# A change to a kernel

A Trainium2 kernel in Tile for eight cores. Each change is traced through the code before it is run; then its result is given, and at the end why.

## The inputs

From the reference program:

~~~python
kernel_name = 'mk_decoder_preln_d1_seqx_r4_ddf99a'
~~~

The reference program's inputs, by name, type and shape, before any split over the cores:

~~~text
x: bfloat16 [16, 256, 256]
ctx_1024: bfloat16 [16, 256, 256]
L0_attn_w_qkv: bfloat16 [256, 768]
L0_attn_w_out: bfloat16 [256, 256]
L0_xattn_igate_kernel: bfloat16 [768, 4]
L0_xattn_igate_bias: bfloat16 [4]
L0_xattn_fgate_kernel: bfloat16 [768, 4]
L0_xattn_fgate_bias: bfloat16 [4]
L0_xattn_outnorm_scale: bfloat16 [256]
L0_ffn_centroids: bfloat16 [16, 256]
L0_ffn_expert_biases: bfloat16 [16]
L0_ffn_Wr: bfloat16 [16, 256, 256]
L0_ffn_br: bfloat16 [16, 256]
L0_ffn_Ws: bfloat16 [2, 256, 256]
L0_ffn_bs: bfloat16 [2, 256]
~~~

## The kernel

This version passes the check below. Parts that the changes do not touch are left out, as marked.

~~~python
import ml_dtypes
import numpy as np
import concourse.bass as bass
import concourse.tile as tile
from concourse import mybir
F32 = mybir.dt.float32
BF16 = mybir.dt.bfloat16
ALU = mybir.AluOpType
ACT = mybir.ActivationFunctionType
# ... lines 10 to 15 stand in the diff
        "x": (core, None, None),
        "ctx_1024": (core, None, None),
        "L0_ffn_Wr": (core, None, None),
    }
def _tables():
    inv = (1.0 / np.float32(10000.0) ** (np.arange(0, 16, 2, dtype=np.float32) / np.float32(16))).astype(np.float32)
    freqs = np.outer(np.arange(256, dtype=np.float32), inv).astype(np.float32)
    ct = np.repeat(np.cos(freqs), 2, axis=1)
    st = np.repeat(np.sin(freqs), 2, axis=1)
    st[:, 0::2] *= -1.0
# ... lines 26 to 38 stand in the diff
    ca = np.concatenate([ident, perm], axis=1).astype(ml_dtypes.bfloat16)
    cb = np.concatenate([mnat, mnat, mtr, mtr, cenb, ntri, -np.ones((128, 128)), hcol], axis=1).astype(ml_dtypes.bfloat16)
    return cs.astype(np.float32), nid, ca, cb
def kernel(tc, ins, outs):
# ... lines 43 to 50 left out
    V, S, G, T = nc.vector, nc.scalar, nc.gpsimd, nc.tensor
    cs_np, nid_np, ca_np, cb_np = _tables()
    d_cs = nc.inline_tensor(cs_np, name="c_cs")
    d_nid = nc.inline_tensor(nid_np, name="c_nid")
# ... lines 55 to 65 stand in the diff
        wq_sb = C.tile([P, 2, 768], BF16, name="wq_sb")
        nc.scalar.dma_start(out=wq_sb[:], in_=wqkv.rearrange("(c p) n -> p c n", p=P))
        ca = C.tile([P, 256], BF16, name="ca")
        nc.sync.dma_start(out=ca[:], in_=d_ca[:])
        S.preload_act_table_set("natural_log_exp_and_others")
        cst = C.tile([P, 256], F32, name="cst")
        nc.sync.dma_start(out=cst[:], in_=d_cs[:])
        nc.sync.dma_start(out=x_sb[:, 2:4, :], in_=xv[:, 2:4, :])
        wr_sb = C.tile([P, 2, 2, 256], BF16, name="wr_sb")
# ... lines 75 to 86 stand in the diff
        gbrow = C.tile([1, 8], BF16, name="gbrow")
        nc.sync.dma_start(out=gbrow[:, 0:4], in_=bfg.rearrange("(o h) -> o h", o=1))
        nc.sync.dma_start(out=gbrow[:, 4:8], in_=big_.rearrange("(o h) -> o h", o=1))
# ... lines 90 to 99 left out
        bss = C.tile([2, 256], BF16, name="bss")
        nc.sync.dma_start(out=bss[:], in_=bs[:, :])
# ... lines 102 to 108 stand in the diff
        one_c = C.tile([P, 1], F32, name="one_c")
        V.memset(one_c[:], 1.0)
        ones_row = C.tile([1, 256], BF16, name="ones_row")
# ... lines 112 to 134 stand in the diff
            pw = mm_tile([P, 512])
            for _ in range(n):
                T.matmul(pw[:, 0:cols], lhsT=junk[:, 0:128], rhs=junk[:, 0:cols], start=True, stop=True)
        g4s, ngs = [], []
        for t in range(4):
            g4 = C.tile([P, 4, 32], BF16, name=f"g4{t}")
            G.memset(g4[:].rearrange("p b c -> p (b c)").bitcast(F32), 0.0)
            g4s.append(g4)
        m2f = []
        for t in range(4):
            m = C.tile([P, 8], F32, name=f"m2f{t}")
            G.memset(m[:], 3.0e38)
            m2f.append(m)
        def rstd_of(src_tiles, n, tag):
            mv = W.tile([P, n, 2], F32, name=f"mv{tag}", tag=f"mv{tag}")
            sts = []
            for s in src_tiles:
                st = W.tile([P, 6], F32, name="bnst", tag="bnst", bufs=4)
# ... lines 153 to 163 left out
        def wprep(e):
            pt = tr_tile([P, 2, 256])
            for dc in range(2):
                for oc in range(2):
                    T.transpose(pt[:, dc, oc * 128 : oc * 128 + 128], wr_sb[:, e, oc, dc * 128 : dc * 128 + 128], ident)
            V.tensor_copy(out=wrt_my[:, e, :, :], in_=pt[:])
            if e == 0:
                return
            with tc.collective(replica_groups=[list(range(8))], shared_outs=[wrt[:]], sems=1) as cc:
                (recv,) = cc.sems
                inc = cc.remote_dma_broadcast_einops(
                    wrt[:], wrt_my[:].rearrange("p e c o -> p (e c o)"), remote_sem=recv, repeat="R p f -> S p R f"
                )
                cc.wait_inc(recv, inc, acquire=[wrt[:]])
        wpad = C.tile([P, 2, 32, 32], BF16, name="wpad")
        wqh = wq_sb[:, :, 0:512].rearrange("p c (h d) -> p c h d", d=16)
        def pad_weights(hs, copy):
            copy(out=wpad[:, :, hs, 0:16], in_=wqh[:, :, hs, :])
            for r in range(2):
                copy(out=wpad[:, :, hs, 16 + r : 32 : 2], in_=wqh[:, :, hs, 1 - r : 16 : 2])
        xnT = C.tile([P, 2, 512], BF16, name="xnT")
        kT = C.tile([P, 2, 4, 256], BF16, name="kT")
        qT1 = C.tile([P, 2, 4, 256], BF16, name="qT1")
        x1 = C.tile([P, 4, 256], F32, name="x1")
        x2 = C.tile([P, 4, 256], F32, name="x2")
        oscb = C.tile([P, 256], BF16, name="oscb")
        ctxT = C.tile([P, 2, 512], BF16, name="ctxT")
        wsT = C.tile([P, 2, 256], BF16, name="wsT")
        cenT = C.tile([P, 2, 16], BF16, name="cenT")
        wg8 = C.tile([P, 4, 8], BF16, name="wg8")
        def front_stats(b):
            return rstd_of([x_sb[:, t, :] for t in (2 * b, 2 * b + 1)], 2, "a")
        def normed(src, b, mv_rs):
            mv, rs = mv_rs
            xns = []
            for i in range(2):
                xn = W.tile([P, 256], BF16, name="xn", tag="xn", bufs=4)
# ... lines 201 to 212 stand in the diff
            gs = slice(2 * g2, 2 * g2 + 2)
            hb, dst = ((0, qcss[b][:, gs, :]), (16, kT[:, b, gs, :]))[side]
            pp = mm_tile([P, 2, 256])
            for k in range(2):
                h0 = hb + 8 * g2 + 4 * k
                for c in range(2):
                    T.matmul(
                        pp[:, k, :],
                        lhsT=wpad[:, c, h0 : h0 + 4, :].rearrange("p h d -> p (h d)"),
                        rhs=xnT[:, c, b * 256 : b * 256 + 256],
                        start=c == 0,
# ... lines 224 to 234 stand in the diff
                t = 2 * b + i
                for c in range(2):
                    T.matmul(pv[:, i, :], lhsT=xnT[:, c, t * 128 : t * 128 + 128], rhs=wq_sb[:, c, 512:768], start=c == 0, stop=c == 1)
            for i in range(2):
                S.copy(out=vaug[:, b, :, i, :, 0:16], in_=pv[:, i, :].rearrange("p (g h d) -> p g h d", g=4, h=4))
# ... lines 240 to 245 stand in the diff
                T.matmul(ps[:, jj, 0:256], lhsT=kT[r, b, g, 0:128], rhs=qT1[r, b, g, :], start=True, stop=True)
                T.matmul(ps[:, jj, 256:384], lhsT=kT[r, b, g, 128:256], rhs=qT1[r, b, g, 128:256], start=True, stop=True)
            return ps
        def probs(ps):
            pT = W.tile([P, 2, 512], BF16, name="pT", tag="pT", bufs=4)
            S.activation(out=pT[:, :, 0:384], in_=ps[:, :, 0:384], func=ACT.Exp, scale=0.25)
            dg = pT[:].rearrange("p j (a m) -> p j a m", a=2)[:, :, :, 0:128]
            G.affine_select(out=dg, in_=dg, pattern=[[0, 2], [0, 2], [1, 128]], compare_op=ALU.is_ge, fill=0.0, base=0, channel_multiplier=-1)
            return pT
        ria = C.tile([P, 2, 2, 16], F32, name="ria")
        on = C.tile([P, 2, 2, 2, 2, 64], BF16, name="on")
        oaccs = {}
        def pv_step(b, s_, pT):
            if s_ % 4 == 0:
                oaccs[b] = mm_tile([P, 2, 2, 4, 17])
            oacc = oaccs[b]
            g, jp = divmod(s_, 2)
            g2 = g % 2
# ... lines 264 to 268 left out
            if s_ % 4 == 3:
                ov = oacc[:].rearrange("p i g h d -> p (i g h) d")
# ... lines 271 to 279 left out
        def out_tr(b, i, copy):
            pt = tr_tile([P, 2, 128])
            for c in range(2):
                T.transpose(pt[:, c, :], on[:, b, c, i].rearrange("p g f -> p (g f)"), ident)
            oTs[b, i] = W.tile([P, 2, 128], BF16, name="oT", tag="oT", bufs=4)
            copy(out=oTs[b, i][:], in_=pt[:])
        def out_proj(b, i):
            t = 2 * b + i
            pa = mm_tile([P, 256])
# ... lines 289 to 315 stand in the diff
                    V.tensor_reduce(out=nm[:, 0:1], in_=sn[:, 0:128], axis=AX.X, op=ALU.max, negate=True)
                    V.tensor_reduce(out=nm[:, 1:2], in_=sn[:, 128:384], axis=AX.X, op=ALU.max, negate=True)
                    V.tensor_scalar(out=nm[:], in0=nm[:], scalar1=0.25, scalar2=None, op0=ALU.mult)
                    pb = W.tile([P, 384], BF16, name="pb", tag="pb", bufs=1)
                    S.activation(out=pb[:, 0:128], in_=sn[:, 0:128], func=ACT.Exp, scale=0.25, bias=nm[:, 0:1])
                    S.activation(out=pb[:, 128:384], in_=sn[:, 128:384], func=ACT.Exp, scale=0.25, bias=nm[:, 1:2])
                    pt = tr_tile([P, 384])
                    for k in range(3):
                        T.transpose(pt[:, 128 * k : 128 * k + 128], pb[:, 128 * k : 128 * k + 128], ident)
                    pT = W.tile([P, 384], BF16, name="pTr", tag="pTr", bufs=1)
                    V.tensor_copy(out=pT[:], in_=pt[:])
                    v0, v1 = va[:, 0, h, :], va[:, 1, h, :]
# ... lines 328 to 352 stand in the diff
            for k in range(2):
                T.transpose(pm[:, k, :], mx[:, k : k + 1], ident)
            m2 = W.tile([1, 2], F32, name="m2", tag="m2")
            V.tensor_reduce(out=m2[:, 0:1], in_=pm[:, 0, :], axis=AX.X, op=ALU.max)
            V.tensor_reduce(out=m2[:, 1:2], in_=pm[:, 1, :], axis=AX.X, op=ALU.min)
            lo = W.tile([1, 1], F32, name="lo", tag="lo")
            V.tensor_scalar(out=lo[:], in0=m2[:, 1:2], scalar1=1e-25, scalar2=None, op0=ALU.is_lt)
            fl = W.tile([1, 1], mybir.dt.int32, name="fl", tag="fl")
            V.scalar_tensor_tensor(out=fl[:], in0=m2[:, 0:1], scalar=1e15, in1=lo[:], op0=ALU.is_gt, op1=ALU.max)
            return fl
        def prep_ctxT(b):
            pt = tr_tile([P, 2, 256])
            for i in range(2):
                for c in range(2):
                    T.transpose(pt[:, c, i * 128 : i * 128 + 128], ctx_sb[:, 2 * b + i, c * 128 : c * 128 + 128], ident)
            V.tensor_copy(out=ctxT[:, :, b * 256 : b * 256 + 256], in_=pt[:])
        def prep_vc(b, copy):
            pv = mm_tile([P, 2, 256])
            for i in range(2):
                for c in range(2):
                    tk = slice((2 * b + i) * 128, (2 * b + i) * 128 + 128)
                    T.matmul(pv[:, i, c * 128 : c * 128 + 128], lhsT=ctxT[:, c, tk], rhs=cenb, start=True, stop=True)
            copy(out=vc[:, 2 * b : 2 * b + 2, :, :], in_=pv[:].rearrange("p i (h d) -> p i h d", d=64))
        def prep_gw():
# ... lines 377 to 385 stand in the diff
            po = mm_tile([P, 256])
            T.matmul(po[:], lhsT=ones_row[:, 0:128], rhs=osc_row[:], start=True, stop=True)
            V.tensor_copy(out=oscb[:], in_=po[:])
            pt = tr_tile([P, 2, 256])
            for dc in range(2):
                for oc in range(2):
                    T.transpose(pt[:, dc, oc * 128 : oc * 128 + 128], wsm[:, oc, dc * 128 : dc * 128 + 128], ident)
            V.tensor_scalar(out=wsT[:], in0=pt[:], scalar1=0.5, scalar2=None, op0=ALU.mult)
            pt = tr_tile([P, 2, 16])
            for c in range(2):
                T.transpose(pt[:, c, :], cen_sb[:, c * 128 : c * 128 + 128], ident[0:16, 0:16])
            V.tensor_copy(out=cenT[:], in_=pt[:])
# ... lines 398 to 476 stand in the diff
            o = b * 256
            qT = qTs[b]
            r = slice(64 * (h % 2), 64 * (h % 2) + 64)
            hp = h // 2
            pk = PB.tile([P, 384], F32, name="pk", tag="h", bufs=4)
            T.matmul(pk[:, 0:256], lhsT=ctxT[r, hp, o : o + 128], rhs=qT[r, hp, :], start=True, stop=True)
            T.matmul(pk[:, 256:384], lhsT=ctxT[r, hp, o + 128 : o + 256], rhs=qT[r, hp, 128:256], start=True, stop=True)
# ... lines 484 to 496 stand in the diff
            V.tensor_tensor(out=cm[:], in0=qks[:, hb, :], in1=D[:, 0:384], op=ALU.mult)
            return cm
        def values(b, h, cm):
            t0, t1_ = 2 * b, 2 * b + 1
# ... lines 501 to 507 stand in the diff
            T.matmul(cv[:, 1, h, :], lhsT=cm[:, 256:384], rhs=vc[:, t1_, h, :], start=False, stop=True)
            T.matmul(dn[:, 1, h : h + 1], lhsT=cm[:, 128:256], rhs=ones_col[:], start=True, stop=False)
            T.matmul(dn[:, 1, h : h + 1], lhsT=cm[:, 256:384], rhs=ones_col[:], start=False, stop=True)
# ... lines 511 to 524 stand in the diff
            V.reciprocal(out=r[:], in_=den[:])
            for i in range(2):
                V.tensor_reduce(out=ss[:, i], in_=sq[:, i], axis=AX.X, op=ALU.add)
            V.tensor_tensor(out=ss[:], in0=ss[:], in1=r[:], op=ALU.mult)
            V.tensor_tensor(out=ss[:], in0=ss[:], in1=r[:], op=ALU.mult)
            S.activation(out=ss[:], in_=ss[:], func=ACT.Ln, scale=1.0 / 64, bias=eps[:])
            S.activation(out=ss[:], in_=ss[:], func=ACT.Exp, scale=-0.5)
            V.tensor_tensor(out=r[:], in0=r[:], in1=ss[:], op=ALU.mult)
            nm = W.tile([P, 2, 4, 64], BF16, name="nm", tag="nm")
            for i, t in enumerate(Ts):
                V.tensor_tensor(out=nm[:, i], in0=cv[:, i], in1=r[:, i].unsqueeze(2).to_broadcast([P, 4, 64]), op=ALU.mult)
                nv = nm[:, i].rearrange("p h d -> p (h d)")
                V.tensor_tensor(out=nv, in0=nv, in1=oscb[:], op=ALU.mult)
                V.tensor_tensor(out=x2[:, t, :], in0=nv, in1=x1[:, t, :], op=ALU.add)
# ... lines 539 to 541 left out
        def moe_u(t):
            mv, rs = rstd_of([x2[:, t, :]], 1, "c")
            ub = W.tile([P, 256], BF16, name="ub", tag="ub")
            V.tensor_scalar(out=ub[:], in0=x2[:, t, :], scalar1=mv[:, 0, 0:1], scalar2=rs[:], op0=ALU.subtract, op1=ALU.mult)
            s1 = W.tile([P, 2], F32, name="s1", tag="s1")
            G.tensor_scalar(out=s1[:, 0:1], in0=rs[:], scalar1=1.0, scalar2=None, op0=ALU.add)
            G.tensor_tensor(out=s1[:, 1:2], in0=rs[:], in1=mv[:, 0, 0:1], op=ALU.mult)
            xu = W.tile([P, 256], F32, name="xu", tag="xu")
            G.tensor_scalar(out=xu[:], in0=x2[:, t, :], scalar1=s1[:, 0:1], scalar2=s1[:, 1:2], op0=ALU.mult, op1=ALU.subtract)
            pt = tr_tile([P, 2, 128])
            for c in range(2):
                T.transpose(pt[:, c, :], ub[:, c * 128 : c * 128 + 128], ident)
            uT = W.tile([P, 2, 128], BF16, name="uT", tag="uT")
            S.copy(out=uT[:], in_=pt[:])
            ms[t] = [uT, xu]
        def moe_route(t):
            uT, _ = ms[t]
            g4 = g4s[t]
            pr = mm_tile([P, 16])
# ... lines 561 to 615 left out
        def moe_out(t):
            xu, po = ms[t][1], ms[t][3]
            V.tensor_tensor(out=osb[:, t, :], in0=po[:], in1=xu[:], op=ALU.add)
        def gather(t):
            with tc.collective(replica_groups=[list(range(8))], shared_outs=[oall[:, t]], sems=1) as cc:
                (recv,) = cc.sems
                inc = cc.remote_dma_broadcast_einops(oall[:, t], osb[:, t, :], remote_sem=recv, repeat="R p f -> S p R f")
                cc.wait_inc(recv, inc, acquire=[oall[:, t]])
            b, i = divmod(t, 2)
# ... lines 625 to 669 stand in the diff
                for k, sb in enumerate(steps):
                    pTs.append(probs(pend[k]))
                    if k + 2 < 16:
                        pend.append(scores(PA, *steps[k + 2]))
                    if k > 0:
# ... lines 675 to 718 stand in the diff
                    moe_gu(PB, 0, k)
                moe_base(0)
# ... lines 721 to 723 left out
                for t in range(4):
                    if t + 1 < 4:
                        moe_gu(PB, t + 1, 0)
                        moe_gu(PB, t + 1, 1)
# ... lines 728 to 744 left out
~~~

## The check

Each version is built for the chip and then run in the instruction-level simulator with its race detector on. The run must end, and the outputs must be finite and agree with the reference within bounds. A version can fail by a data race, a semaphore race, a deadlock, NaN or inf, wrong values, a read of memory that it has not written, or a refusal by the build. The simulator fills memory that was never written with NaN and refuses most reads of bytes that still belong to an earlier tile. Tile gives a tile its slot at its first write; tiles of one tag take their slots in the order in which the code first writes them, while other ready work may be reordered; a deadlock over slots is found when the kernel is built.

## Change 1, to the kernel above

~~~diff
--- before.py
+++ after.py
@@ -10,6 +10,7 @@
 AX = mybir.AxisListType
 P = 128
 BIG = 1.0e30
+WARM_S = 2
 def input_shard_spec():
     core = ("core_a", "core_b", "hbm")
     return {
@@ -26,13 +27,13 @@
     cs = np.tile(np.concatenate([ct.T, st.T], axis=0), (4, 1))
     i = np.arange(128)
     ntri = np.where(i[:, None] <= i[None, :], -1.0, 0.0)
-    nid = -np.eye(8, dtype=np.float32)
+    nid = -np.eye(4, dtype=np.float32)
     ident = np.eye(128, dtype=np.float32)
     perm = ((i[:, None] // 32 == i[None, :] // 32) & (i[:, None] % 16 == i[None, :] % 16)).astype(np.float32)
     mnat = np.where(i[None, :] <= i[:, None], 0.0, -BIG)
     mtr = np.where(i[None, :] >= i[:, None], 0.0, -BIG)
-    hcol = np.zeros((128, 8), np.float32)
-    for h in range(8):
+    hcol = np.zeros((128, 4), np.float32)
+    for h in range(4):
         for j in range(2):
             hcol[32 * j + h, h] = 1.0
     cenb = ident - (i[:, None] // 64 == i[None, :] // 64) / 64.0
@@ -55,11 +56,10 @@
     d_ca = nc.inline_tensor(ca_np, name="c_ca")
     d_cb = nc.inline_tensor(cb_np, name="c_cb")
     with tc.sbuf_pool(name="cst", bufs=1) as C, tc.sbuf_pool(name="wk", bufs=2) as W, tc.psum_pool(name="ps", bufs=4) as PS:
-        bank = [PS, "g"]
         def tr_tile(shape, dt=BF16):
-            return bank[0].tile(shape, dt, name="tr", tag=bank[1], bufs=4)
+            return PS.tile(shape, dt, name="tr", tag="g", bufs=4)
         def mm_tile(shape):
-            return bank[0].tile(shape, F32, name="mm", tag=bank[1], bufs=4)
+            return PS.tile(shape, F32, name="mm", tag="g", bufs=4)
         x_sb = C.tile([P, 4, 256], BF16, name="x_sb")
         xv = x.rearrange("b (t p) d -> p (b t) d", p=P)
         nc.sync.dma_start(out=x_sb[:, 0:2, :], in_=xv[:, 0:2, :])
@@ -75,12 +75,12 @@
         nc.sync.dma_start(out=wr_sb[:], in_=Wr.rearrange("e (c p) d -> p e c d", p=P))
         ctx_sb = C.tile([P, 4, 256], BF16, name="ctx_sb")
         nc.sync.dma_start(out=ctx_sb[:], in_=ctx.rearrange("b (t p) d -> p (b t) d", p=P))
-        cb = C.tile([P, 904], BF16, name="cb")
+        cb = C.tile([P, 900], BF16, name="cb")
         nc.sync.dma_start(out=cb[:], in_=d_cb[:])
         wo_sb = C.tile([P, 2, 256], BF16, name="wo_sb")
         nc.sync.dma_start(out=wo_sb[:], in_=wout.rearrange("(c p) n -> p c n", p=P))
-        nid8 = C.tile([8, 8], F32, name="nid8")
-        nc.sync.dma_start(out=nid8[:], in_=d_nid[:])
+        nid4 = C.tile([4, 4], F32, name="nid4")
+        nc.sync.dma_start(out=nid4[:], in_=d_nid[:])
         wg_sb = C.tile([P, 6, 2, 4], BF16, name="wg_sb")
         nc.sync.dma_start(out=wg_sb[:, :, 0, :], in_=wfg.rearrange("(c p) n -> p c n", p=P))
         nc.sync.dma_start(out=wg_sb[:, :, 1, :], in_=wig.rearrange("(c p) n -> p c n", p=P))
@@ -102,7 +102,7 @@
         ident, perm = ca[:, 0:128], ca[:, 128:256]
         mnat2 = cb[:, 0:256].rearrange("p (a m) -> p a m", a=2)
         mtr2 = cb[:, 256:512].rearrange("p (a m) -> p a m", a=2)
-        cenb, hcol = cb[:, 512:640], cb[:, 896:904]
+        cenb, hcol = cb[:, 512:640], cb[:, 896:900]
         ntri2, ntri, nones = cb[:, 640:896], cb[:, 640:768], cb[:, 768:896]
         eps = C.tile([P, 1], F32, name="eps")
         V.memset(eps[:], 1e-5)
@@ -112,23 +112,19 @@
         G.memset(ones_row[:], 1.0)
         half_row = C.tile([2, 128], BF16, name="half_row")
         G.memset(half_row[:], 0.5)
-        onesf = C.tile([8, 256], F32, name="onesf")
+        onesf = C.tile([4, 256], F32, name="onesf")
         G.memset(onesf[:], 1.0)
         vaug = C.tile([P, 2, 4, 2, 4, 17], BF16, name="vaug")
         G.memset(vaug[:].rearrange("p b g i h d -> p (b g i h) d")[:, :, 16:17], 1.0)
         vc = C.tile([P, 4, 4, 64], BF16, name="vc")
         ones_col = C.tile([P, 1], BF16, name="ones_col")
         V.memset(ones_col[:], 1.0)
-        mr = C.tile([P, 256], BF16, name="mr")
-        G.memset(mr[:].bitcast(F32), 0.0)
-        lfh = C.tile([P, 2, 20], BF16, name="lfh")
-        G.memset(lfh[:].rearrange("p a b -> p (a b)").bitcast(F32), 0.0)
-        lfl = C.tile([P, 2, 20], BF16, name="lfl")
-        G.memset(lfl[:].rearrange("p a b -> p (a b)").bitcast(F32), 0.0)
-        wgi = C.tile([P, 4, 2, 8], BF16, name="wgi")
-        G.memset(wgi[:].rearrange("p a b c -> p (a b c)").bitcast(F32), 0.0)
-        gbi = C.tile([1, 2, 8], BF16, name="gbi")
-        G.memset(gbi[:].rearrange("p a b -> p (a b)").bitcast(F32), 0.0)
+        mrs = []
+        for b in range(2):
+            mr = C.tile([P, 256], BF16, name=f"mr{b}")
+            G.memset(mr[:].bitcast(F32), 0.0)
+            mrs.append(mr)
+        gb2 = C.tile([1, 2, 8], BF16, name="gb2")
         junk = C.tile([P, 512], BF16, name="junk")
         V.memset(junk[:].bitcast(F32), 0.0)
         def warm(n, cols=512):
@@ -201,12 +197,12 @@
                 V.tensor_scalar(out=xn[:], in0=src[:, 2 * b + i, :], scalar1=mv[:, i, 0:1], scalar2=rs[:, i : i + 1], op0=ALU.subtract, op1=ALU.mult)
                 xns.append(xn)
             return xns
-        def front_tr(b, xns):
+        def front_tr(b, xns, copy):
             pt = tr_tile([P, 2, 256])
             for i in range(2):
                 for c in range(2):
                     T.transpose(pt[:, c, i * 128 : i * 128 + 128], xns[i][:, c * 128 : c * 128 + 128], ident)
-            S.copy(out=xnT[:, :, b * 256 : b * 256 + 256], in_=pt[:])
+            copy(out=xnT[:, :, b * 256 : b * 256 + 256], in_=pt[:])
         qcss = [C.tile([P, 4, 256], BF16, name=f"qcs{b}") for b in range(2)]
         def front_qk(b, g2, side):
             csb = cst[:].unsqueeze(1).to_broadcast([P, 2, 256])
@@ -224,11 +220,11 @@
                         stop=c == 1,
                     )
             V.tensor_tensor(out=dst, in0=pp[:], in1=csb, op=ALU.mult)
-        def front_perm(b, g2):
+        def front_perm(b, g2, copy):
             pr = mm_tile([P, 2, 256])
             for k in range(2):
                 T.matmul(pr[:, k, :], lhsT=perm, rhs=qcss[b][:, 2 * g2 + k, :], start=True, stop=True)
-            S.copy(out=qT1[:, b, 2 * g2 : 2 * g2 + 2, :], in_=pr[:])
+            copy(out=qT1[:, b, 2 * g2 : 2 * g2 + 2, :], in_=pr[:])
         def front_v(b):
             pv = mm_tile([P, 2, 256])
             for i in range(2):
@@ -240,6 +236,8 @@
         def scores(PA, b, s_):
             g, jp = divmod(s_, 2)
             ps = PA.tile([P, 2, 512], F32, name="sc", tag="sc", bufs=2)
+            for jj in range(WARM_S):
+                T.matmul(ps[:, jj, 384:512], lhsT=junk[:, 0:128], rhs=junk[:, 0:128], start=True, stop=True)
             for jj in range(2):
                 j = 2 * jp + jj
                 r = slice(32 * j, 32 * j + 32)
@@ -289,27 +287,28 @@
             for c in range(2):
                 T.matmul(pa[:], lhsT=oTs[b, i][:, c, :], rhs=wo_sb[:, c, :], start=c == 0, stop=c == 1)
             V.tensor_tensor(out=x1[:, t, :], in0=pa[:], in1=x_sb[:, t, :], op=ALU.add)
-        def redo():
+        def redo(b):
             kf = kT[:].rearrange("p b g t -> p (b g t)")
             qf = qT1[:].rearrange("p b g t -> p (b g t)")
             vf = vaug[:].rearrange("p b g i h d -> p (b g i h d)")
-            onr = W.tile([P, 2, 2, 2, 2, 64], BF16, name="onr", tag="onr", bufs=1)
-            of = onr[:].rearrange("p b c g i f -> p (b c g i f)")
-            with tc.For_i(0, 8, 1) as bg:
+            onr = W.tile([P, 2, 2, 2, 64], BF16, name="onr", tag="onr", bufs=1)
+            of = onr[:].rearrange("p c g i f -> p (c g i f)")
+            with tc.For_i(0, 4, 1) as ig:
                 qc = W.tile([P, 256], BF16, name="qc", tag="qc", bufs=1)
-                V.tensor_copy(out=qc[:], in_=qf[:, bass.ds(bg * 256, 256)])
+                V.tensor_copy(out=qc[:], in_=qf[:, bass.ds(ig * 256 + b * 1024, 256)])
                 kc = W.tile([P, 256], BF16, name="kc", tag="kc", bufs=1)
-                V.tensor_copy(out=kc[:], in_=kf[:, bass.ds(bg * 256, 256)])
+                V.tensor_copy(out=kc[:], in_=kf[:, bass.ds(ig * 256 + b * 1024, 256)])
                 va = W.tile([P, 2, 4, 17], BF16, name="va", tag="va", bufs=1)
-                V.tensor_copy(out=va[:].rearrange("p i h d -> p (i h d)"), in_=vf[:, bass.ds(bg * 136, 136)])
-                oacc = mm_tile([P, 2, 4, 17])
+                V.tensor_copy(out=va[:].rearrange("p i h d -> p (i h d)"), in_=vf[:, bass.ds(ig * 136 + b * 544, 136)])
+                bk = mm_tile([P, 512])
+                oacc = bk[:, 256:392].rearrange("p (i h d) -> p i h d", i=2, h=4)
                 for h in range(4):
                     r = slice(32 * h, 32 * h + 32)
-                    pn = mm_tile([P, 384])
-                    T.matmul(pn[:, 0:128], lhsT=qc[r, 0:128], rhs=kc[r, 0:128], start=True, stop=True)
-                    T.matmul(pn[:, 128:384], lhsT=qc[r, 128:256], rhs=kc[r, :], start=True, stop=True)
                     sn = W.tile([P, 512], F32, name="sn", tag="sn", bufs=1)
-                    V.tensor_copy(out=sn[:, 0:384], in_=pn[:])
+                    T.matmul(bk[:, 0:128], lhsT=qc[r, 0:128], rhs=kc[r, 0:128], start=True, stop=True)
+                    V.tensor_copy(out=sn[:, 0:128], in_=bk[:, 0:128])
+                    T.matmul(bk[:, 0:256], lhsT=qc[r, 128:256], rhs=kc[r, :], start=True, stop=True)
+                    V.tensor_copy(out=sn[:, 128:384], in_=bk[:, 0:256])
                     dg = sn[:].rearrange("p (a m) -> p a m", a=2)[:, :, 0:128]
                     G.affine_select(out=dg, in_=dg, pattern=[[0, 2], [-1, 128]], compare_op=ALU.is_ge, fill=-BIG, base=0, channel_multiplier=1)
                     nm = W.tile([P, 2], F32, name="nmr", tag="nmr", bufs=1)
@@ -328,25 +327,28 @@
                     T.matmul(oacc[:, 0, h, :], lhsT=pT[:, 0:128], rhs=v0, start=True, stop=True)
                     T.matmul(oacc[:, 1, h, :], lhsT=pT[:, 128:256], rhs=v0, start=True, stop=False)
                     T.matmul(oacc[:, 1, h, :], lhsT=pT[:, 256:384], rhs=v1, start=False, stop=True)
-                ov = oacc[:].rearrange("p i h d -> p (i h) d")
+                ov = oacc.rearrange("p i h d -> p (i h) d")
                 ri = W.tile([P, 8], F32, name="rir", tag="rir", bufs=1)
                 V.reciprocal(out=ri[:], in_=ov[:, :, 16])
                 V.tensor_tensor(
-                    out=of[:, bass.ds(bg * 128, 128)].rearrange("p (h d) -> p h d", d=16),
+                    out=of[:, bass.ds(ig * 128, 128)].rearrange("p (h d) -> p h d", d=16),
                     in0=ov[:, :, 0:16],
                     in1=ri[:].unsqueeze(2).to_broadcast([P, 8, 16]),
                     op=ALU.mult,
                 )
-            for b in range(2):
-                for c in range(2):
-                    V.tensor_copy(out=on[:, b, c], in_=onr[:, b, c].rearrange("p g i f -> p i g f"))
-                for i in range(2):
-                    out_tr(b, i, V.tensor_copy)
-                    out_proj(b, i)
-                mlstm_tr(b, normed(x1, b, mlstm_stats(b)))
-        def unsafe_flag():
+            for c in range(2):
+                V.tensor_copy(out=on[:, b, c], in_=onr[:, c].rearrange("p g i f -> p i g f"))
+            for i in range(2):
+                out_tr(b, i, V.tensor_copy)
+                out_proj(b, i)
+            mlstm_tr(b, normed(x1, b, mlstm_stats(b)))
+        def redo_if_unsafe(b, fl):
+            flag = nc.values_load(fl[0:1, 0:1], skip_runtime_bounds_check_because="the flag is a comparison result, 0 or 1")
+            with tc.If(flag != 0, preferred_fallthrough_block=False):
+                redo(b)
+        def unsafe_flag(b):
             mx = W.tile([P, 2], BF16, name="mx", tag="mx")
-            rr = ria[:].rearrange("p b c h -> p (b c h)")
+            rr = ria[:, b].rearrange("p c h -> p (c h)")
             V.tensor_reduce(out=mx[:, 0:1], in_=rr, axis=AX.X, op=ALU.max)
             V.tensor_reduce(out=mx[:, 1:2], in_=rr, axis=AX.X, op=ALU.min)
             pm = tr_tile([1, 2, 128])
@@ -377,9 +379,7 @@
             wgv = wg_sb[:].rearrange("p c g h -> p c (g h)")
             G.tensor_scalar(out=wg8[:, 0:2], in0=wgv[:, 0:2], scalar1=8.0, scalar2=None, op0=ALU.mult)
             G.tensor_tensor(out=wg8[:, 2:4], in0=wgv[:, 2:4], in1=wgv[:, 4:6], op=ALU.add)
-            for b in range(2):
-                G.tensor_copy(out=wgi[:, :, b, 4 * b : 4 * b + 4], in_=wg8[:, :, 4:8])
-                G.tensor_copy(out=gbi[:, b, 4 * b : 4 * b + 4], in_=gbrow[:, 4:8])
+            G.tensor_copy(out=gb2[:], in_=gbrow[:].unsqueeze(1).to_broadcast([1, 2, 8]))
             G.tensor_tensor(out=wsm[:], in0=ws_sb[:, 0], in1=ws_sb[:, 1], op=ALU.add)
         wsm = C.tile([P, 2, 256], BF16, name="wsm")
         def prep_b():
@@ -398,79 +398,80 @@
         qTs = [C.tile([P, 2, 256], BF16, name=f"mq{b}") for b in range(2)]
         def mlstm_stats(b):
             return rstd_of([x1[:, t, :] for t in (2 * b, 2 * b + 1)], 2, "b")
-        def mlstm_tr(b, xns):
+        def mlstm_tr(b, xns, dve=False):
             pt = tr_tile([P, 2, 256])
             for i in range(2):
                 for c in range(2):
                     T.transpose(pt[:, c, i * 128 : i * 128 + 128], xns[i][:, c * 128 : c * 128 + 128], ident)
-            S.mul(out=qTs[b][:], in_=pt[:], mul=0.125)
+            if dve:
+                V.tensor_scalar(out=qTs[b][:], in0=pt[:], scalar1=0.125, scalar2=None, op0=ALU.mult)
+            else:
+                S.mul(out=qTs[b][:], in_=pt[:], mul=0.125)
         gt = {}
-        def gates_ctx():
-            bk = mm_tile([P, 512])
-            pf = gt["pf"] = bk[:, 256:288].rearrange("p (t k) -> p t k", t=4)
-            prow = gt["prow"] = bk[0:8, 0:256]
-            for t in range(4):
-                T.matmul(pf[:, t, :], lhsT=ones_row[:, 0:128], rhs=gbrow[:], start=t == 0, stop=False, skip_group_check=True)
-                for c in range(2):
-                    T.matmul(pf[:, t, :], lhsT=ctxT[:, c, t * 128 : t * 128 + 128], rhs=wg8[:, 2 + c, :], start=False, stop=False, skip_group_check=True)
-            for b in range(2):
-                T.matmul(prow, lhsT=gbi[:, b, :], rhs=ones_row[:], start=False, stop=False, skip_group_check=True)
-                for c in range(2):
-                    T.matmul(prow, lhsT=wgi[:, 2 + c, b, :], rhs=ctxT[:, c, b * 256 : b * 256 + 256], start=False, stop=False, skip_group_check=True)
-        def gates():
-            pf, prow = gt["pf"], gt["prow"]
-            for t in range(4):
-                b, i = divmod(t, 2)
-                for c in range(2):
-                    T.matmul(pf[:, t, :], lhsT=qTs[b][:, c, i * 128 : i * 128 + 128], rhs=wg8[:, c, :], start=False, stop=c == 1, skip_group_check=True)
-            for b in range(2):
-                for c in range(2):
-                    T.matmul(prow, lhsT=wgi[:, c, b, :], rhs=qTs[b][:, c, :], start=False, stop=False, skip_group_check=True)
-            lf = W.tile([P, 4, 4], F32, name="lf", tag="lf", bufs=1)
-            ex = W.tile([P, 4, 4], F32, name="ex", tag="ex", bufs=1)
+        def gates_ctx(PB, b):
+            o = b * 256
+            pf = PB.tile([P, 2, 8], F32, name="pf", tag="h", bufs=4)
+            prow = PB.tile([4, 256], F32, name="prow", tag="h", bufs=4)
+            T.matmul(pf[:].rearrange("p i k -> p (i k)"), lhsT=ones_row[:, 0:128], rhs=gb2[:].rearrange("p i k -> p (i k)"), start=True, stop=False, skip_group_check=True)
+            for i in range(2):
+                for c in range(2):
+                    T.matmul(pf[:, i, :], lhsT=ctxT[:, c, o + i * 128 : o + i * 128 + 128], rhs=wg8[:, 2 + c, :], start=False, stop=False, skip_group_check=True)
+            T.matmul(prow[:], lhsT=gbrow[:, 4:8], rhs=ones_row[:], start=True, stop=False, skip_group_check=True)
+            for c in range(2):
+                T.matmul(prow[:], lhsT=wg8[:, 2 + c, 4:8], rhs=ctxT[:, c, o : o + 256], start=False, stop=False, skip_group_check=True)
+            gt["pf", b], gt["prow", b] = pf, prow
+        def gates_q(b):
+            pf, prow = gt["pf", b], gt["prow", b]
+            qT = qTs[b]
+            for i in range(2):
+                for c in range(2):
+                    T.matmul(pf[:, i, :], lhsT=qT[:, c, i * 128 : i * 128 + 128], rhs=wg8[:, c, :], start=False, stop=c == 1, skip_group_check=True)
+            for c in range(2):
+                T.matmul(prow[:], lhsT=wg8[:, c, 4:8], rhs=qT[:, c, :], start=False, stop=False, skip_group_check=True)
+            lf = W.tile([P, 2, 4], F32, name="lf", tag="lf")
+            ex = W.tile([P, 2, 4], F32, name="ex", tag="ex")
             fp = pf[:, :, 0:4]
             S.activation(out=ex[:], in_=fp, func=ACT.Abs)
             S.activation(out=ex[:], in_=ex[:], func=ACT.Exp, scale=-1.0)
             S.activation(out=ex[:], in_=ex[:], func=ACT.Ln, bias=one_c[:])
             V.scalar_tensor_tensor(out=lf[:], in0=fp, scalar=0.0, in1=ex[:], op0=ALU.min, op1=ALU.subtract)
-            def padded(tl):
-                return tl[:, :, 0:16].rearrange("p b (i h) -> p b i h", i=2)[:, :, :, 0:4]
-            lfv = lf[:].rearrange("p (b i) h -> p b i h", b=2)
-            V.tensor_copy(out=padded(lfh), in_=lfv)
-            ai = W.tile([P, 4, 4], F32, name="ai", tag="ai", bufs=1)
-            V.tensor_tensor(out=padded(lfl), in0=lfv, in1=padded(lfh), op=ALU.subtract)
+            lfh = W.tile([P, 2, 4], BF16, name="lfh", tag="lfh")
+            lfl = W.tile([P, 2, 4], BF16, name="lfl", tag="lfl")
+            V.tensor_copy(out=lfh[:], in_=lf[:])
+            V.tensor_tensor(out=lfl[:], in0=lf[:], in1=lfh[:], op=ALU.subtract)
+            ai = W.tile([P, 2, 4], F32, name="ai", tag="ai")
             V.tensor_copy(out=ai[:], in_=pf[:, :, 4:8])
-            for tl in (lfh, lfl):
-                fl = tl[:].rearrange("p a b -> p (a b)")
-                for b in range(2):
-                    T.matmul(prow, lhsT=fl[:, 16 * b : 16 * b + 8], rhs=ntri2, start=False, stop=False, skip_group_check=True)
-                    T.matmul(prow[:, 128:256], lhsT=fl[:, 16 * b + 8 : 16 * b + 16], rhs=ntri, start=False, stop=tl is lfl and b == 1, skip_group_check=True)
-            M = W.tile([8, 256], F32, name="M", tag="M", bufs=1)
-            V.tensor_tensor_scan(out=M[:], data0=onesf[:], data1=prow, initial=-3.0e38, op0=ALU.mult, op1=ALU.max)
-            pcs = mm_tile([P, 3, 2, 8])
-            gt["dn"] = pcs
-            def cs_mm(dst, i, first, last):
+            gt["lf", b], gt["ai", b] = (lfh, lfl), ai
+        def gates_cs(b):
+            prow, lfs = gt["prow", b], gt["lf", b]
+            mr = mrs[b]
+            for tl in lfs:
+                T.matmul(prow[:], lhsT=tl[:, 0, :], rhs=ntri2, start=False, stop=False, skip_group_check=True)
+                T.matmul(prow[:, 128:256], lhsT=tl[:, 1, :], rhs=ntri, start=False, stop=tl is lfs[1], skip_group_check=True)
+            M = W.tile([4, 256], F32, name="M", tag="M")
+            V.tensor_tensor_scan(out=M[:], data0=onesf[:], data1=prow[:], initial=-3.0e38, op0=ALU.mult, op1=ALU.max)
+            V.tensor_scalar(out=mr[0:4], in0=M[:], scalar1=-1.0, scalar2=None, op0=ALU.mult)
+            V.scalar_tensor_tensor(out=mr[32:36], in0=M[:], scalar=-1.0, in1=mr[0:4], op0=ALU.mult, op1=ALU.subtract)
+            pcs = mm_tile([P, 3, 2, 4])
+            def cs_mm(dst, i, last):
                 todo = [(ntri, 0)] if i == 0 else [(nones, 0), (ntri, 1)]
-                todo = [(w, padded(tl)[:, :, ii, :]) for tl in (lfh, lfl) for w, ii in todo]
+                todo = [(w, tl[:, ii, :]) for tl in lfs for w, ii in todo]
                 for k, (w, rhs) in enumerate(todo):
-                    T.matmul(dst, lhsT=w, rhs=rhs, start=first and k == 0, stop=last and k == len(todo) - 1, skip_group_check=True)
-            for i in range(2):
-                cs_mm(pcs[:, 0, i, :], i, True, True)
-            for i in range(2):
-                cs_mm(pcs[:, 1, i, :], i, True, False)
-                T.matmul(pcs[:, 1, i, :], lhsT=M[:, i * 128 : i * 128 + 128], rhs=nid8[:], start=False, stop=True, skip_group_check=True)
-            V.tensor_scalar(out=mr[0:8], in0=M[:], scalar1=-1.0, scalar2=None, op0=ALU.mult)
-            V.scalar_tensor_tensor(out=mr[32:40], in0=M[:], scalar=-1.0, in1=mr[0:8], op0=ALU.mult, op1=ALU.subtract)
-            at = W.tile([P, 2, 8], F32, name="at", tag="at", bufs=1)
-            V.tensor_tensor(
-                out=at[:].rearrange("p i (b h) -> p i b h", b=2),
-                in0=ai[:].rearrange("p (b i) h -> p i b h", b=2),
-                in1=pcs[:, 0].rearrange("p i (b h) -> p i b h", b=2),
-                op=ALU.add,
-            )
-            et = W.tile([P, 2, 8], F32, name="et", tag="et", bufs=1)
+                    T.matmul(dst, lhsT=w, rhs=rhs, start=k == 0, stop=last and k == len(todo) - 1, skip_group_check=True)
+            for i in range(2):
+                cs_mm(pcs[:, 0, i, :], i, True)
+            at = W.tile([P, 2, 4], F32, name="at", tag="at")
+            V.tensor_tensor(out=at[:], in0=gt["ai", b][:], in1=pcs[:, 0], op=ALU.add)
+            gt["pcs", b], gt["at", b], gt["M", b] = pcs, at, M
+            gt["cs_mm", b] = cs_mm
+        def gates_e(b):
+            pcs, M = gt["pcs", b], gt["M", b]
+            for i in range(2):
+                gt["cs_mm", b](pcs[:, 1, i, :], i, False)
+                T.matmul(pcs[:, 1, i, :], lhsT=M[:, i * 128 : i * 128 + 128], rhs=nid4[:], start=False, stop=True, skip_group_check=True)
+            et = W.tile([P, 2, 4], F32, name="et", tag="et")
             S.activation(out=et[:], in_=pcs[:, 1], func=ACT.Exp)
-            gt["at"], gt["et"] = at, et
+            gt["et", b] = et
         cvs = {}
         qks = C.tile([P, 8, 384], BF16, name="qks")
         def qk_raw(PB, b, h, copy):
@@ -484,13 +485,13 @@
             copy(out=qks[:, 4 * b + h, :], in_=pk[:])
         def decay(PB, b, h):
             hb = 4 * b + h
-            at = gt["at"]
+            at, mr = gt["at", b], mrs[b]
             pd = PB.tile([P, 384], F32, name="pd", tag="h", bufs=4)
-            T.matmul(pd[:, 0:256], lhsT=hcol[:, hb : hb + 1].to_broadcast([P, 128]), rhs=mr[:], start=True, stop=True)
-            T.matmul(pd[:, 256:384], lhsT=hcol[:, hb : hb + 1].to_broadcast([P, 128]), rhs=mr[:, 128:256], start=True, stop=True)
+            T.matmul(pd[:, 0:256], lhsT=hcol[:, h : h + 1].to_broadcast([P, 128]), rhs=mr[:], start=True, stop=True)
+            T.matmul(pd[:, 256:384], lhsT=hcol[:, h : h + 1].to_broadcast([P, 128]), rhs=mr[:, 128:256], start=True, stop=True)
             D = W.tile([P, 512], BF16, name="D", tag="D", bufs=4)
-            S.activation(out=D[:, 0:256], in_=pd[:, 0:256], func=ACT.Exp, bias=at[:, 0, hb : hb + 1])
-            S.activation(out=D[:, 256:384], in_=pd[:, 256:384], func=ACT.Exp, bias=at[:, 1, hb : hb + 1])
+            S.activation(out=D[:, 0:256], in_=pd[:, 0:256], func=ACT.Exp, bias=at[:, 0, h : h + 1])
+            S.activation(out=D[:, 256:384], in_=pd[:, 256:384], func=ACT.Exp, bias=at[:, 1, h : h + 1])
             dg = D[:].rearrange("p (a m) -> p a m", a=2)[:, :, 0:128]
             G.affine_select(out=dg, in_=dg, pattern=[[0, 2], [1, 128]], compare_op=ALU.is_ge, fill=0.0, base=0, channel_multiplier=-1)
             cm = W.tile([P, 384], BF16, name="cm", tag="cm", bufs=4)
@@ -501,7 +502,7 @@
             if h == 0:
                 cvs[b] = mm_tile([P, 2, 4, 64])
             cv = cvs[b]
-            dn = gt["dn"][:, 2, b, :].rearrange("p (i h) -> p i h", i=2)
+            dn = gt["pcs", b][:, 2]
             T.matmul(cv[:, 0, h, :], lhsT=cm[:, 0:128], rhs=vc[:, t0, h, :], start=True, stop=True)
             T.matmul(dn[:, 0, h : h + 1], lhsT=cm[:, 0:128], rhs=ones_col[:], start=True, stop=True)
             T.matmul(cv[:, 1, h, :], lhsT=cm[:, 128:256], rhs=vc[:, t0, h, :], start=True, stop=False)
@@ -511,14 +512,14 @@
         def mlstm_out(b):
             Ts = (2 * b, 2 * b + 1)
             cv = cvs[b]
-            et = gt["et"]
-            dn = gt["dn"][:, 2, b, :].rearrange("p (i h) -> p i h", i=2)
+            et = gt["et", b]
+            dn = gt["pcs", b][:, 2]
             sq = W.tile([P, 2, 4, 64], F32, name="sq", tag="sq")
             ss = W.tile([P, 2, 4], F32, name="ss", tag="ss")
             for i in range(2):
                 S.activation(out=sq[:, i], in_=cv[:, i], func=ACT.Square)
             den = W.tile([P, 2, 4], F32, name="den", tag="den")
-            V.scalar_tensor_tensor(out=den[:], in0=dn, scalar=-1.0, in1=et[:, :, 4 * b : 4 * b + 4], op0=ALU.mult, op1=ALU.max)
+            V.scalar_tensor_tensor(out=den[:], in0=dn, scalar=-1.0, in1=et[:], op0=ALU.mult, op1=ALU.max)
             V.tensor_tensor(out=den[:], in0=den[:], in1=dn, op=ALU.max)
             V.tensor_scalar(out=den[:], in0=den[:], scalar1=1e-6, scalar2=None, op0=ALU.add)
             r = W.tile([P, 2, 4], F32, name="r", tag="r")
@@ -625,45 +626,46 @@
             ov = out.rearrange("(r b) (t p) d -> t b p r d", b=2, p=P)
             nc.sync.dma_start(out=ov[i, b], in_=oall[:, t])
         PE, DVE = mybir.EngineType.PE, mybir.EngineType.DVE
+        VC = V.tensor_copy
         with tc.manual_schedule(engines={PE, DVE}):
             warm(10)
             st0 = front_stats(0)
-            pad_weights(slice(0, 16), V.tensor_copy)
+            pad_weights(slice(0, 16), VC)
             xn0 = normed(x_sb, 0, st0)
-            front_tr(0, xn0)
-            pad_weights(slice(16, 32), V.tensor_copy)
+            front_tr(0, xn0, S.copy)
+            pad_weights(slice(16, 32), VC)
             warm(3)
             st1 = front_stats(1)
             front_qk(0, 0, 0)
             front_qk(0, 0, 1)
             front_qk(0, 1, 0)
             xn1 = normed(x_sb, 1, st1)
-            front_perm(0, 0)
+            front_perm(0, 0, S.copy)
             front_qk(0, 1, 1)
             front_v(0)
-            front_tr(1, xn1)
-            front_perm(0, 1)
+            front_tr(1, xn1, VC)
+            front_perm(0, 1, S.copy)
         prep_gw()
         steps = [(b, s_) for b in range(2) for s_ in range(8)]
+        st = {}
         with tc.manual_schedule(engines={PE}):
             with tc.psum_pool(name="psa", bufs=2) as PA:
-                st = {}
                 extra = {
                     0: [lambda: front_qk(1, 0, 0)],
                     1: [lambda: front_qk(1, 0, 1)],
                     2: [lambda: front_v(1)],
                     3: [lambda: front_qk(1, 1, 0)],
                     4: [lambda: front_qk(1, 1, 1)],
-                    5: [lambda: front_perm(1, 0)],
-                    6: [lambda: front_perm(1, 1)],
+                    5: [lambda: front_perm(1, 0, VC)],
+                    6: [lambda: front_perm(1, 1, VC)],
                     7: [lambda: prep_ctxT(0)],
                     8: [lambda: prep_ctxT(1)],
-                    9: [lambda: out_tr(0, 0, V.tensor_copy), lambda: out_tr(0, 1, V.tensor_copy)],
-                    10: [lambda: out_proj(0, 0), lambda: out_proj(0, 1), lambda: st.update(x=normed(x1, 0, mlstm_stats(0)))],
+                    9: [lambda: out_tr(0, 0, VC), lambda: out_tr(0, 1, VC)],
+                    10: [lambda: out_proj(0, 0), lambda: out_proj(0, 1), lambda: st.update(x0=normed(x1, 0, mlstm_stats(0)))],
                     11: [lambda: wprep(0)],
-                    12: [lambda: wprep(1)],
-                    13: [lambda: prep_vc(0, V.tensor_copy)],
-                    14: [lambda: prep_vc(1, V.tensor_copy)],
+                    12: [lambda: st.update(f0=unsafe_flag(0))],
+                    13: [lambda: wprep(1)],
+                    14: [lambda: mlstm_tr(0, st["x0"], True), lambda: redo_if_unsafe(0, st["f0"])],
                 }
                 pend = [scores(PA, *steps[0]), scores(PA, *steps[1])]
                 pTs = []
@@ -675,44 +677,57 @@
                         pv_step(*steps[k - 1], pTs[k - 1])
                     for f in extra.get(k, ()):
                         f()
-                gates_ctx()
                 pv_step(*steps[15], pTs[15])
             with tc.psum_pool(name="psb", bufs=4) as PB:
-                mlstm_tr(0, st["x"])
+                gates_ctx(PB, 0)
+                gates_q(0)
                 out_tr(1, 0, S.copy)
                 out_tr(1, 1, S.copy)
                 qk_raw(PB, 0, 0, S.copy)
                 out_proj(1, 0)
                 out_proj(1, 1)
-                xq = normed(x1, 1, mlstm_stats(1))
-                for h in range(1, 4):
-                    qk_raw(PB, 0, h, S.copy)
+                x1q = normed(x1, 1, mlstm_stats(1))
+                gates_cs(0)
+                qk_raw(PB, 0, 1, S.copy)
+                fl1 = unsafe_flag(1)
+                prep_vc(0, S.copy)
+                gates_e(0)
+                cms = {}
+                cms[0, 0] = decay(PB, 0, 0)
+                cms[0, 1] = decay(PB, 0, 1)
+                qk_raw(PB, 0, 2, VC)
+                qk_raw(PB, 0, 3, VC)
+                mlstm_tr(1, x1q)
+                redo_if_unsafe(1, fl1)
+                gates_ctx(PB, 1)
+                cms[0, 2] = decay(PB, 0, 2)
+                values(0, 0, cms[0, 0])
+                gates_q(1)
+                cms[0, 3] = decay(PB, 0, 3)
+                values(0, 1, cms[0, 1])
+                qk_raw(PB, 1, 0, VC)
+                values(0, 2, cms[0, 2])
+                qk_raw(PB, 1, 1, VC)
                 prep_b()
-                fl = unsafe_flag()
-                mlstm_tr(1, xq)
-                flag = nc.values_load(fl[0:1, 0:1], skip_runtime_bounds_check_because="the flag is a comparison result, 0 or 1")
-                with tc.If(flag != 0, preferred_fallthrough_block=False):
-                    bank[:] = [PB, "h"]
-                    redo()
-                    for h in range(4):
-                        qk_raw(PB, 0, h, S.copy)
-                    bank[:] = [PS, "g"]
-                with tc.manual_schedule(engines={DVE}):
-                    gates()
-                for h in range(4):
-                    qk_raw(PB, 1, h, S.copy)
-                heads = [(b, h) for b in range(2) for h in range(4)]
-                cms = [decay(PB, *heads[0]), decay(PB, *heads[1]), decay(PB, *heads[2])]
-                for k, bh in enumerate(heads):
-                    if k + 3 < 8:
-                        cms.append(decay(PB, *heads[k + 3]))
-                    values(*bh, cms[k])
-                    if k == 3:
-                        mlstm_out(0)
-                for t in (0, 1):
-                    moe_u(t)
-                for t in (0, 1):
-                    moe_route(t)
+                values(0, 3, cms[0, 3])
+                mlstm_out(0)
+                gates_cs(1)
+                qk_raw(PB, 1, 2, VC)
+                qk_raw(PB, 1, 3, VC)
+                prep_vc(1, S.copy)
+                gates_e(1)
+                cms[1, 0] = decay(PB, 1, 0)
+                cms[1, 1] = decay(PB, 1, 1)
+                moe_u(0)
+                moe_u(1)
+                cms[1, 2] = decay(PB, 1, 2)
+                values(1, 0, cms[1, 0])
+                moe_route(0)
+                cms[1, 3] = decay(PB, 1, 3)
+                values(1, 1, cms[1, 1])
+                moe_route(1)
+                values(1, 2, cms[1, 2])
+                values(1, 3, cms[1, 3])
                 mlstm_out(1)
                 moe_gT(0)
                 for k in range(4):
~~~

### Trace

**1. Hunks in order.**
- `WARM_S = 2` is added. `nid` shrinks to 4×4 and `hcol` to `[128, 4]`.
- The `bank` switch is gone; `tr_tile` and `mm_tile` always use `PS` tag "g", 4 slots.
- `cb` is 900 wide, `nid4` is `[4, 4]`, `onesf` is `[4, 256]`. There are two `mrs` tiles and a new `gb2`; `lfh`, `lfl`, `wgi`, `gbi` are no longer constants.
- `front_tr` and `front_perm` take `copy`.
- `scores` gains two junk matmuls into columns 384:512.
- `redo(b)`, `redo_if_unsafe(b, fl)` and `unsafe_flag(b)` work per batch. `redo` shares one bank, `bk`, between scores and `oacc`.
- `prep_gw` fills `gb2`. `mlstm_tr` gets a DVE form.
- The gates split into `gates_ctx`, `gates_q`, `gates_cs`, `gates_e` per batch, with `pf` and `prow` in `PB` tag "h".
- `decay`, `values`, `mlstm_out` index per batch, and the schedule is rewritten.

**2. Constant widths.** `cb_np` is 128·4 + 128 (`cenb`) + 128 (`ntri`) + 128 (`-ones`) + 4 = 900, which equals the tile. `hcol` starts at 896, and `cb[:, 896:900]` fits. `hcol[32*j+h, h]` selects rows h and 32+h, matching `mr[0:4]` and `mr[32:36]`. `decay` contracts all 128 rows of `mr`, and the other rows come from `G.memset(mr[:].bitcast(F32), 0.0)` on each tile. Closed.

**3. Do the junk matmuls harm the scores?** `ps` is `[P, 2, 512]` F32, so each `jj` is one 2 KiB bank. The junk takes 384:512, the scores 0:384, and `probs` reads `ps[:, :, 0:384]`. The junk's start clears bits before the scores, whose matmuls are all `start=True, stop=True`. `junk` is zeroed by `V.memset`. Could the full-row junk collide with the 32-row score matmul in the same bank? The Trainium skill (the PSUM page) reports collisions for different row tiles of one tiling mode. The junk uses all 128 rows, so it shares array rows with every score tile, and its matmuls are earlier in the PE stream; the two score row tiles go to different banks. The skill does not measure a mix of sizes, so a small doubt stays.

**4. PSUM space.** `PS` has 4 banks; `PA` has 2 tiles of 2 banks = 4, later replaced by `PB` with 4. The total stays at 8.

**5. Redo indices.** `kT` has 4·256 = 1024 columns per batch and `vaug` 4·136 = 544, as in `ig * 256 + b * 1024` and `ig * 136 + b * 544`. The last trip for b=1 covers 1792:2048 and 952:1088, both exact ends. `onr` is c·256 + g·128, so `ig * 128` with ig = 2c+g fits 512.

**6. Does `bk` lose a result through a shared bank?** For h=0: the matmul fills 0:128, DVE copies it, the matmul refills 0:256, DVE copies it, then `oacc` at 256:392 is written. For h=1 the score's start clears bits over the bank but not data. Each open pair, `start=True, stop=False` then `start=False, stop=True` on `oacc[:, 1, h, :]`, is adjacent, so no foreign start falls between. The `sn` copies fill 0:384, and the diagonal view touches 0:128 and 256:384. DVE and PE accesses to the one tile are ordered by Tile. Closed through h=3.

**7. Is batch 0 recovery ordered?** `pv_step` for step 7 runs at k=8, finishing `ria[:, 0]`; `unsafe_flag(0)` is at k=12. At k=14, `mlstm_tr(0, ...)` comes first, then `redo_if_unsafe(0, ...)`, which rewrites `on[:, 0]`, `x1` tiles 0 and 1 and `qTs[0]`. `gates_q(0)` and `qk_raw(PB, 0, ...)` read `qTs[0]` only later, so dropping the old repeated `qk_raw` is right. Batch 1: the flag follows `pv_step(*steps[15], ...)`, and the redo precedes `gates_q(1)` and `qk_raw(PB, 1, 0, VC)`.

**8. Slots of "g" at each redo.** At k=14 one long-lived tile exists: `oaccs[1]`, opened by `pv_step(12)` at k=13. Earlier transposes are drained by their copies. `redo` needs `bk` plus a transpose: 3 of 4. At the second redo `pcs` for b=0 is the long holder, `cvs[0]` being opened later in `values(0, 0, ...)`; again 3 of 4. The tail holds `pcs` and `cv` of b=1, leaving two for `moe_route`; b=0's pair is released by `mlstm_out(0)`, which precedes `gates_cs(1)`. Part of `moe_route` is left out.

**9. Slots of "h".** `gates_ctx(PB, 0)` takes two. `pf` is released after `ai` in `gates_q(0)`, `prow` after the scan in `gates_cs(0)`. For b=1 the same pair is held while `decay(0, 2)`, and `prow` alone while `decay(0, 3)`, `qk_raw(1, 0)` and `qk_raw(1, 1)`, rotate through the rest, each drained by ACT or DVE without needing a later "h" tile. No cycle appears.

**10. Accumulation in `pf` and `prow`.** `pf` starts once over all 16 columns with `gb2`, `[1, 2, 8]`; both i then accumulate in a private bank. `prow` starts with `gbrow[:, 4:8]` against `ones_row`, giving `[4, 256]`, then ctx, q and the log-forget terms. The last stop covers 128:256 only, but the skill says `last_mm` has no observable effect, and the accumulating calls pass `skip_group_check=True`.

**11. `pcs` sharing one bank.** `[P, 3, 2, 4]`: slot 0 is finished in `gates_cs`. In `gates_e`, for each i, `cs_mm` starts, accumulates, then the `M`·`nid4` product ([4,128] by [4,4]) closes before the next i starts. `dn` in slot 2 comes after, and each `dn[:, 1, h]` pair is adjacent. Starts clear bits but not finished data. For i=1 `todo` takes `nones` with `tl[:, 0]` and `ntri` with `tl[:, 1]`, for both high and low parts: four products. Closed.

**12. Engines and quadrants.** `G.tensor_copy` into `gb2` is SBUF to SBUF. The scan reads one PSUM input, `prow[:]`, and `onesf` `[4, 256]`. The store into `mr[32:36]` has both inputs starting at partition 0. The den step reads `dn` from PSUM and `et` from SBUF. Each has at most one PSUM tensor input.

**13. W tiles and producers.** `cm` has 4 slots, enough for all four of b=0, and `cms[1, 0]` follows `values(0, 3, ...)`. `xn` has 4; two are live in a redo. `vc` is filled by `prep_vc(0)` before `values(0, 0)` and by `prep_vc(1)` before `values(1, 0)`. `prep_b` writes `oscb` before `mlstm_out(0)`. `lfh`, `lfl`, `M`, `at`, `et` have two buffers, one per batch.

**14. Early schedule.** `scores` for step 8 is issued at k=6 and reads group 0 of `qT1`; `front_perm(1, 0, VC)` at k=5 writes groups 0 and 1. Step 12 is issued at k=10, after `front_perm(1, 1, VC)` at k=6. `front_tr(1, xn1, VC)` follows `xn1` on DVE.

**15. Weighing.** No fault was found. The riskiest new access is `redo`'s reuse of `bk` beside `oacc`, closed by the adjacent start/stop pair and the DVE copies. Remaining doubt is the conditional loop amid `PA` while the collective of `wprep(1)` may be open, and the mixed row sizes of step 3. The forecast is a pass.

Verdict before the run: it passes the check (chance of passing: 77 in 100).

### Result

The version deadlocked.

~~~text
concourse.bass_interp.DeadlockException: Deadlock detected!
Tile mm_714 (needed by I-694, BassTileConditionalBlock from kernel.py::347) is waiting for a slot of tag 'g' of pool 'ps' (bufs=4); only 1 of that tag's slots is held (by mm_654), but this control-flow block can't start until as many are free as its body uses.
If the tiles on a line above must be live at the same time, raise bufs= for their tag or give some of them another tag.
Core 0, ins I-858, InstMatmult from kernel.py::264 deadlocked waiting for instruction I-694, BassTileConditionalBlock from kernel.py::347 to start in instruction I-858
Core 0, ins I-859, InstMatmult from kernel.py::265 deadlocked waiting for instruction I-858, InstMatmult from kernel.py::264 to start in instruction I-859
Core 0, ins I-860, InstMatmult from kernel.py::266 deadlocked waiting for instruction I-858, InstMatmult from kernel.py::264 to start in instruction I-860
Core 0, ins I-860, InstMatmult from kernel.py::266 deadlocked waiting for instruction I-859, InstMatmult from kernel.py::265 to start in instruction I-860
Core 0, ins I-861, InstMatmult from kernel.py::264 deadlocked waiting for instruction I-860, InstMatmult from kernel.py::266 to start in instruction I-861
Core 0, ins I-861, InstMatmult from kernel.py::264 deadlocked waiting for instruction I-858, InstMatmult from kernel.py::264 to start in instruction I-861
Core 0, ins I-862, InstMatmult from kernel.py::265 deadlocked waiting for instruction I-860, InstMatmult from kernel.py::266 to start in instruction I-862
Core 0, ins I-862, InstMatmult from kernel.py::265 deadlocked waiting for instruction I-861, InstMatmult from kernel.py::264 to start in instruction I-862
Core 0, ins I-863, InstMatmult from kernel.py::266 deadlocked waiting for instruction I-860, InstMatmult from concourse/kerne
~~~

## Trying a fix

The message says `mm_714`, needed by conditional block I-694, waits for tag `g` of pool `ps` while `mm_654` holds one of four slots. The block starts only with as many free as its body uses; the transposes and projections in `redo` evidently take that to four, so step 8's "3 of 4" is the wrong test. `mm_654` is likely `oaccs[1]`, opened at k=13 by `pv_step` of `steps[12]`; the line for key 14 sets the block before the remaining matmuls of lines 264 to 266, which would free it. The print is cut. With the body of `redo` as it is, a repair needs four free slots. At k=12 `steps[11]` has closed its accumulator, and `x0` exists. The second redo repeats the slip: `pcs` is held until `mlstm_out(0)`. Its place suits tag `h`, whose earlier tiles are all drained.

~~~diff
--- before.py
+++ after.py
@@ -57,8 +57,9 @@
     d_cb = nc.inline_tensor(cb_np, name="c_cb")
     with tc.sbuf_pool(name="cst", bufs=1) as C, tc.sbuf_pool(name="wk", bufs=2) as W, tc.psum_pool(name="ps", bufs=4) as PS:
+        bank = [PS, "g"]
         def tr_tile(shape, dt=BF16):
-            return PS.tile(shape, dt, name="tr", tag="g", bufs=4)
+            return bank[0].tile(shape, dt, name="tr", tag=bank[1], bufs=4)
         def mm_tile(shape):
-            return PS.tile(shape, F32, name="mm", tag="g", bufs=4)
+            return bank[0].tile(shape, F32, name="mm", tag=bank[1], bufs=4)
         x_sb = C.tile([P, 4, 256], BF16, name="x_sb")
         xv = x.rearrange("b (t p) d -> p (b t) d", p=P)
@@ -664,7 +665,6 @@
                     10: [lambda: out_proj(0, 0), lambda: out_proj(0, 1), lambda: st.update(x0=normed(x1, 0, mlstm_stats(0)))],
                     11: [lambda: wprep(0)],
-                    12: [lambda: st.update(f0=unsafe_flag(0))],
+                    12: [lambda: st.update(f0=unsafe_flag(0)), lambda: mlstm_tr(0, st["x0"], True), lambda: redo_if_unsafe(0, st["f0"])],
                     13: [lambda: wprep(1)],
-                    14: [lambda: mlstm_tr(0, st["x0"], True), lambda: redo_if_unsafe(0, st["f0"])],
                 }
                 pend = [scores(PA, *steps[0]), scores(PA, *steps[1])]
@@ -699,5 +699,7 @@
                 qk_raw(PB, 0, 3, VC)
                 mlstm_tr(1, x1q)
+                bank[:] = [PB, "h"]
                 redo_if_unsafe(1, fl1)
+                bank[:] = [PS, "g"]
                 gates_ctx(PB, 1)
                 cms[0, 2] = decay(PB, 0, 2)
~~~

At k=12 no `g` tile stays open across the first block, and `oaccs[1]` is reopened only at k=13. At the second block `pf` and `prow` of batch 0 have had their last readers and the `pk` and `pd` tiles drain without later matmuls, so all four `h` slots come free; `pcs` stays in `g`. PSUM totals are unchanged. The risk is another tag of the body, or left-out lines that keep a tile longer, or a fault hidden behind the deadlock. Chance of passing: 77 in 100.

The patched version passed the check.

The run confirms that the deadlock is gone in the check; it was not run on a chip. The patch cures the fault. The two halves were run together, so neither the need for the second redo's move to `h` nor its own effect is proven. Given up are batch 0's place at k=14, after `wprep(1)`, and the removal of the `bank` switch. The first call might also follow `pv_step(*steps[15], pTs[15])`, which no run tried.

## Why change 1 failed

At k=14 the open 'g' tile is `oaccs[1]`. The message shows matmuls of lines 264 to 266, which by their place belong to `pv_step` though they are left out of the print, waiting for the block to start, so the block and the tile's last writes wait for each other. Before the change the If came after all `pv_step` calls, and `bank[:] = [PB, "h"]` kept its body off 'g', where the bank of `gates_ctx` was still held.

On a chip. The build stops while the instructions are being ordered, so no program exists and nothing reaches a chip.

The trace in hindsight. Step 8 went wrong. It found the right holder, then assumed, without checking, that the block claims slots one at a time as its tiles come and go, so that only simultaneously live tiles matter.

The printed code gave two signs. The body of `redo` makes ten 'g' tiles: `bk`, a transpose for each of four heads, two in `out_tr`, two in `out_proj` and one in `mlstm_tr`. The tag has four slots. The removed `bank[:] = [PB, "h"]` had kept the recovery off 'g'; step 1 noted that removal and no later step asked what it protected.

Step 8's clearance of the second redo rests on the same count. With `pcs` of batch 0 held it would likely stop the same way, though no run tested it alone. The patched version covers both calls: the first runs while no 'g' tile stays open, the second takes its tiles from 'h'.

Step 15 doubted the conditional amid `PA`, but over `wprep(1)`'s collective rather than slots.

To carry over. When a Tile conditional block is moved to where a tile of some tag is still open, count every slot of that tag the body uses, not only those live at once. The block needs them free at its start, and it never starts if a tile that the body does not use holds one of them and is finished only by instructions ordered after the block.
